# A change to a kernel

A Trainium2 kernel in raw Bass. Each change is traced through the code before it is run; then its result is given, and at the end why.

## The inputs

From the reference program:

~~~python
kernel_name = 'mk_adj_resnorm_d4_adj_r2_c7b944'
~~~

The reference program's inputs, by name, type and shape:

~~~text
x: float32 [4096, 128]
adj: float32 [4096, 4096]
L0_gnn_W_msg: float32 [128, 128]
L0_gnn_b_msg: float32 [128]
L0_gnn_W_ih: float32 [384, 128]
L0_gnn_W_hh: float32 [384, 128]
L0_gnn_b_ih: float32 [384]
L0_gnn_b_hh: float32 [384]
L1_gnn_embed: float32 [128, 128]
L1_gnn_layer: float32 [256, 128]
L1_gnn_embed_bias: float32 [128]
L1_gnn_layer_bias: float32 [128]
L2_gnn_H_v: float32 [128, 1]
L3_gnn_v_node_feats: float32 [4096, 128]
L3_gnn_uv_W1: float32 [128, 128]
L3_gnn_uv_b1: float32 [128]
L3_gnn_uv_W2: float32 [128, 128]
L3_gnn_uv_b2: float32 [128]
L3_gnn_uv_W3: float32 [128, 128]
L3_gnn_uv_b3: float32 [128]
L3_gnn_vu_W1: float32 [128, 128]
L3_gnn_vu_b1: float32 [128]
L3_gnn_vu_W2: float32 [128, 128]
L3_gnn_vu_b2: float32 [128]
L3_gnn_vu_W3: float32 [128, 128]
L3_gnn_vu_b3: float32 [128]
~~~

## The kernel

This version passes the check below. Parts that the changes do not touch are left out, as marked.

~~~python
import concourse.bass as bass
from concourse import mybir
from contextlib import ExitStack
FP32 = mybir.dt.float32
ALU = mybir.AluOpType
ACT = mybir.ActivationFunctionType
AX = mybir.AxisListType
N, F = 4096, 128
P = 128
TILES = N // P
BW = 512
BLOCKS = N // BW
QT = BW // P
CHUNKS = TILES // QT
NEG = -1e9
EPS = 1e-7
MAX_TANH = 1.0 - 1e-6
LN_EPS = 1e-5
SLOPE = 0.01
GRU, HYPER, ATTN, MLP0, ROUNDS = 0, 1, 2, 3, 5
PASSES = MLP0 + ROUNDS
SMALL = {GRU: 6, HYPER: 6, ATTN: 1}
GROUPS, TURN_BUFS = TILES // QT, 4
HALF_ROW = N // 2
LOWEST = -3.0e38
(W_MSG, W_IH, W_HH, W_EMBED, W_TOP, W_BOT, W_UV, W_VU, W_ALL) = (0, 1, 4, 7, 8, 9, 10, 13, 16)
(C_MSG, C_IH, C_HH, C_UV, C_VU, C_ALL) = (0, 1, 4, 7, 9, 11)
R_EMBED, R_LAYER, R_HV, R_UV, R_VU, R_ALL = range(6)
class Steps:
    def __init__(self, engine, sem):
        self.engine, self.sem, self.n = engine, sem, 0
    def count(self, instruction):
        self.n += 1
        instruction.then_inc(self.sem, 1)
    def wait(self):
        self.engine.wait_ge(self.sem, self.n)
    def then(self, instruction):
        self.count(instruction)
        self.wait()
    def restart(self):
        self.engine.sem_clear(self.sem)
        self.n = 0
def small_before(layer, b):
    at = {GRU: 0, HYPER: SMALL[GRU] * BLOCKS, ATTN: (SMALL[GRU] + SMALL[HYPER]) * BLOCKS,
          PASSES - 1: (SMALL[GRU] + SMALL[HYPER] + SMALL[ATTN]) * BLOCKS}[layer]
    return b * SMALL.get(layer, 1) + at
def build(nc, adj, adj_rows, x_nodes, x_feats, weights, columns, rows, out):
    with ExitStack() as ctx:
        def sb(name, *shape):
            return ctx.enter_context(nc.sbuf_tensor(name, [P, *shape], FP32))
        def sem(name):
            return ctx.enter_context(nc.semaphore(name))
        ring = sb("ring", CHUNKS, QT, BW)
        nodes = [sb(f"nodes{i}", TILES, F) for i in range(4)]
        x_in, x_gru, lifted, top_part = nodes
        x_hyper, x_attn = x_gru, lifted
        rounds = [x_attn, x_in, x_gru, x_in, x_gru]
        written = [x_in, x_gru, x_in, x_gru, None]
        xT = sb("xT", N)
        w = sb("w", W_ALL, P)
        cols = sb("cols", C_ALL)
        bias_rz = sb("bias_rz", 2)
        brow = sb("brow", R_ALL, F)
        ident = sb("ident", P)
        ones = sb("ones", P)
        x_sq = sb("x_sq", TILES)
        bias_sq = sb("bias_sq", 2)
        aggT = sb("aggT", BW)
        sqT = sb("sqT", BW)
        t = [sb(f"t{i}", BW) for i in range(6)]
        score_row = xT
        mask = sb("mask", 2, HALF_ROW)
        turned = [sb(f"turned{i}", BW) for i in range(TURN_BUFS)]
        half_max = sb("half_max", 2)
        row_max = sb("row_max", 2, QT)
        minus_max = sb("minus_max", QT)
        half_sum = sb("half_sum", 2, 2, QT)
        stats = sb("stats", QT, 6)
        mv = sb("mv", QT, 2)
# ... lines 80 to 82 left out
        acc = ctx.enter_context(nc.psum_tensor("acc", [P, 2, BW], FP32))
        epi = ctx.enter_context(nc.psum_tensor("epi", [P, 6, BW], FP32))
        e = [epi[:, i, :] for i in range(6)]
        adj_loaded = [sem(f"adj_loaded{c}") for c in range(CHUNKS)]
        adj_used = sem("adj_used")
        params_loaded = sem("params_loaded")
        feats_loaded = sem("feats_loaded")
        consts_ready = sem("consts_ready")
        bias_ready = sem("bias_ready")
        agg_copied = sem("agg_copied")
        mm_done = sem("mm_done")
        act_part = sem("act_part")
        dve_part = sem("dve_part")
# ... lines 96 to 102 left out
        nodes_ready = sem("nodes_ready")
        hidden_lin = sem("hidden_lin")
        score_ready = sem("score_ready")
        masked = sem("masked")
        scaled = sem("scaled")
        logits_ready = sem("logits_ready")
        probs_ready = sem("probs_ready")
        probs_turned = sem("probs_turned")
        turn_copied = sem("turn_copied")
        out_ready, out_stored = sem("out_ready"), sem("out_stored")
        dve_steps, pool_steps = sem("dve_steps"), sem("pool_steps")
        SLOTS = {GRU: 5, HYPER: 2, ATTN: 0}
        def mm_before(p, b):
            per = [SLOTS.get(k, 3) for k in range(PASSES)]
            return b * per[p] + sum(per[:p]) * BLOCKS
        block = ctx.enter_context(nc.Block())
        @block.sync
        def _(sp):
            sp.dma_start(w[:, :, :], weights).then_inc(params_loaded, 16)
            sp.dma_start(cols[:, :], columns).then_inc(params_loaded, 16)
            sp.dma_start(brow[:, :, :].rearrange("p r f -> p (r f)"),
                         rows.to_broadcast([P, R_ALL * F])).then_inc(params_loaded, 16)
            def load(g, b, c, first=False):
                if not first:
                    sp.wait_ge(adj_used, (g - 1) * CHUNKS + c + 1)
                sp.dma_start(ring[:, c, :, :], adj[b, c]).then_inc(adj_loaded[c], 16)
            def load_rows(g, b, c):
                sp.wait_ge(adj_used, (g - 1) * CHUNKS + c + 1)
                sp.dma_start(ring[:, c, :, :].rearrange("p q w -> p (q w)"),
                             adj_rows[b, c // 2, :, c % 2, :]).then_inc(adj_loaded[c], 16)
            sp.dma_start(x_in[:, 0:QT, :], x_nodes[:, 0:QT, :]).then_inc(feats_loaded, 16)
            for c in range(CHUNKS):
                load(0, 0, c, first=True)
                if c == 0:
                    sp.dma_start(x_in[:, QT:, :], x_nodes[:, QT:, :]).then_inc(feats_loaded, 16)
            sp.dma_start(xT[:, :], x_feats).then_inc(feats_loaded, 16)
            for p in range(PASSES):
                with sp.Fori(0 if p else 1, BLOCKS) as b:
                    for c in range(CHUNKS):
                        (load_rows if p == ATTN else load)(b + p * BLOCKS, b, c)
            sp.wait_ge(out_stored, 16 * BLOCKS)
        @block.gpsimd
        def _(pool):
            steps = Steps(pool, pool_steps)
            steps.then(nc.gpsimd.memset(ident[:, :], 0.0))
            nc.gpsimd.affine_select(out=ident[:, :], in_=ident[:, :], compare_op=ALU.not_equal,
                                    fill=1.0, base=0, pattern=[[-1, P]],
                                    channel_multiplier=1).then_inc(consts_ready, 1)
            nc.gpsimd.memset(ones[:, :], 1.0).then_inc(consts_ready, 1)
            def store(b):
                pool.wait_ge(out_ready, b + 1)
                nc.gpsimd.dma_start(out[:, bass.ds(b * QT, QT), :],
                                    top_part[:, bass.ds(b * QT, QT), :]).then_inc(out_stored, 16)
            pool.wait_ge(score_ready, BLOCKS)
            with pool.Fori(0, BLOCKS) as b:
                for k in range(QT):
                    pool.wait_ge(masked, b * QT + (k + 1))
                    half = ring[:, 2 * k + 1, :, :].rearrange("p q w -> p (q w)")
                    nc.gpsimd.tensor_tensor(half, half, score_row[:, HALF_ROW:],
                                            ALU.mult).then_inc(scaled, 1)
            with pool.Fori(0, BLOCKS) as b:
                store(b)
        @block.tensor
        def _(pe):
            def mm(o, lhsT, rhs, start=True, stop=True):
                return nc.tensor.matmul(o, lhsT, rhs, start=start, stop=stop)
            def weight(k):
                return w[:, k, :]
            def gru_msg(b):
                pe.wait_ge(agg_copied, b + 1)
                mm(e[0][:, :], weight(W_MSG), aggT[:, :]).then_inc(mm_done, 1)
            def gru_gates(b):
                pe.wait_ge(act_part, b * 2 + 1)
                feats = xT[:, bass.ds(b * BW, BW)]
                for g in range(2):
                    mm(e[1 + g][:, :], weight(W_IH + g), t[0][:, :], stop=False)
                    mm(e[1 + g][:, :], weight(W_HH + g), feats, start=False)
                mm(e[3][:, :], weight(W_IH + 2), t[0][:, :])
                mm(e[4][:, :], weight(W_HH + 2), feats).then_inc(mm_done, 1)
            def to_nodes(dst, src, done):
                for q in range(QT):
                    last = nc.tensor.transpose(dst[:, q * P:(q + 1) * P],
                                               src[:, q * P:(q + 1) * P], ident[:, :])
                last.then_inc(done, 1)
            def gru_turn(b):
                pe.wait_ge(dve_part, b + 1)
                to_nodes(e[5], t[3], mm_done)
            def gru_turn_back(b):
                pe.wait_ge(ln_out, b + 1)
                to_nodes(e[0], t[4], mm_done)
            def gru_embed(b):
                pe.wait_ge(act_part, b * 2 + 2)
                for k, o in ((W_EMBED, e[1]), (W_TOP, e[2])):
                    for q in range(QT):
                        s = slice(q * P, (q + 1) * P)
                        last = mm(o[:, s], t[5][:, s], weight(k))
                last.then_inc(mm_done, 1)
            def hyper_out(b):
                pe.wait_ge(agg_copied, b + (BLOCKS + 1))
                for q in range(QT):
                    s = slice(q * P, (q + 1) * P)
                    mm(e[0][:, s], aggT[:, s], weight(W_BOT))
                for q in range(QT):
                    last = mm(e[1][:, q:q + 1], sqT[:, q * P:(q + 1) * P], ones[:, 0:1])
                last.then_inc(mm_done, 1)
            def hyper_score(b):
                pe.wait_ge(dve_part, b + (BLOCKS + 1))
                to_nodes(e[2], t[4], mm_done)
            def mlp_slots(r):
                k = (W_UV, W_VU)[r % 2]
                n = r * BLOCKS
                def first(b):
                    pe.wait_ge(agg_copied, b + (MLP0 * BLOCKS + n + 1))
                    mm(e[0][:, :], weight(k), aggT[:, :]).then_inc(mm_done, 1)
                def second(b):
                    pe.wait_ge(dve_part, 2 * b + (2 * BLOCKS + 2 * n + 1))
                    mm(e[1][:, :], weight(k + 1), t[0][:, :]).then_inc(mm_done, 1)
                def third(b):
                    pe.wait_ge(dve_part, 2 * b + (2 * BLOCKS + 2 * n + 2))
                    for q in range(QT):
                        s = slice(q * P, (q + 1) * P)
                        last = mm(e[2][:, s], t[1][:, s], weight(k + 2))
                    last.then_inc(mm_done, 1)
                return {0: first, 2: second, 4: third}
            slots = [{0: gru_msg, 1: gru_gates, 3: gru_turn, 5: gru_turn_back, 6: gru_embed},
                     {0: hyper_out, 6: hyper_score}, {}]
            slots += [mlp_slots(r) for r in range(ROUNDS)]
            def run_slot(p, b, c):
                if c in slots[p]:
                    slots[p][c](b)
            def aggregate(p, value, b, bank, before, first=False):
                g = b + p * BLOCKS
                for c in range(CHUNKS):
                    if p and first:
                        pe.wait_ge(nodes_ready, (p - 1) * BLOCKS + c + 1)
                    pe.wait_ge(adj_loaded[c], g * 16 + 16)
                    for q in range(QT):
                        j = c * QT + q
                        last = mm(acc[:, bank, :], value[:, j, :], ring[:, c, q, :],
                                  start=j == 0, stop=j == TILES - 1)
                    last.then_inc(adj_used, 1)
                    if before:
                        run_slot(*before, c)
            def attend(b, bank):
                def turn(k, g):
                    n = k * GROUPS + g
                    if g % (GROUPS // 2) == 0:
                        pe.wait_ge(probs_ready, b * (2 * QT) + (2 * k + 2 * g // GROUPS + 1))
                    if not (first and n < TURN_BUFS):
                        pe.wait_ge(turn_copied, b * (QT * GROUPS) + (n - TURN_BUFS + 1))
                    row = ring[:, 2 * k:2 * k + 2, :, :].rearrange("p c q w -> p (c q w)")
                    for q in range(QT):
                        j = g * QT + q
                        last = nc.tensor.transpose(e[g % TURN_BUFS][:, q * P:(q + 1) * P],
                                                   row[:, j * P:(j + 1) * P], ident[:, :])
                    last.then_inc(probs_turned, 1)
                def aggregate_group(k, g):
                    n = k * GROUPS + g
                    pe.wait_ge(turn_copied, b * (QT * GROUPS) + (n + 1))
                    for q in range(QT):
                        j = g * QT + q
                        last = mm(acc[:, bank, k * P:(k + 1) * P],
                                  turned[g % TURN_BUFS][:, q * P:(q + 1) * P],
                                  x_hyper[:, j, :], start=j == 0, stop=j == TILES - 1)
                    if g % (GROUPS // 2) == GROUPS // 2 - 1:
                        last.then_inc(adj_used, 1)
                first = isinstance(b, int) and b == 0
                every = [(k, g) for k in range(QT) for g in range(GROUPS)]
                for n, (k, g) in enumerate(every):
                    turn(k, g)
                    if n:
                        aggregate_group(*every[n - 1])
                aggregate_group(*every[-1])
            pe.wait_ge(params_loaded, 48)
            pe.wait_ge(consts_ready, 2)
            pe.wait_ge(feats_loaded, 48)
            for p in range(PASSES):
                value = [x_in, lifted, x_hyper, *rounds][p]
                if p == ATTN:
                    for c in range(CHUNKS):
                        run_slot(HYPER, BLOCKS - 1, c)
                    attend(0, 0)
                    with pe.Fori(0, (BLOCKS - 2) // 2) as i:
                        for k in (1, 2):
                            attend(i * 2 + k, k % 2)
                    attend(BLOCKS - 1, (BLOCKS - 1) % 2)
                    continue
                aggregate(p, value, 0, 0, (p - 1, BLOCKS - 1) if p else None, first=True)
                with pe.Fori(0, (BLOCKS - 2) // 2) as i:
                    for k in (1, 2):
                        aggregate(p, value, i * 2 + k, k % 2, (p, i * 2 + (k - 1)))
                aggregate(p, value, BLOCKS - 1, (BLOCKS - 1) % 2, (p, BLOCKS - 2))
            for c in range(CHUNKS):
                run_slot(PASSES - 1, BLOCKS - 1, c)
        @block.scalar
        def _(act):
            def aggregated(p, b):
                act.wait_ge(adj_used, (b + p * BLOCKS) * CHUNKS + CHUNKS)
            def temps_free(p, b):
                if 0 < p < PASSES - 1:
                    act.wait_ge(nodes_ready, b + p * BLOCKS)
                elif not isinstance(b, int):
                    act.wait_ge(nodes_ready if p == 0 else out_ready, b)
            def small(layer, b, k, func):
                act.wait_ge(small_asked, small_before(layer, b) + k)
                nc.scalar.activation(s_out[:, :], s_in[:, :], func).then_inc(small_done, 1)
            def gru(b):
                aggregated(GRU, b)
                nc.scalar.activation(aggT[:, :], acc[:, b % 2, :], ACT.Copy).then_inc(agg_copied, 1)
                temps_free(GRU, b)
                act.wait_ge(mm_done, mm_before(GRU, b) + 1)
                nc.scalar.activation(t[0][:, :], e[0][:, :], ACT.Relu,
                                     bias=cols[:, C_MSG:C_MSG + 1]).then_inc(act_part, 1)
                act.wait_ge(mm_done, mm_before(GRU, b) + 2)
                for g in range(2):
                    last = nc.scalar.activation(t[1 + g][:, :], e[1 + g][:, :], ACT.Sigmoid,
                                                bias=bias_rz[:, g:g + 1])
                last.then_inc(gate_rz, 1)
                act.wait_ge(gate_lin, b + 1)
                nc.scalar.activation(t[3][:, :], t[1][:, :], ACT.Tanh,
                                     bias=cols[:, C_IH + 2:C_IH + 3]).then_inc(gate_new, 1)
                small(GRU, b, 1, ACT.Sqrt)
                act.wait_ge(ln_out, b + 1)
                nc.scalar.activation(x_gru[:, bass.ds(b * QT, QT), :].rearrange("p q f -> p (q f)"),
                                     t[4][:, :], ACT.Copy)
                act.wait_ge(mm_done, mm_before(GRU, b) + 4)
                nc.scalar.activation(t[5][:, :], e[0][:, :], ACT.Copy).then_inc(act_part, 1)
                act.wait_ge(mm_done, mm_before(GRU, b) + 5)
                nc.scalar.activation(t[0][:, :], e[1][:, :], ACT.Copy).then_inc(w_copied, 1)
                nc.scalar.activation(top_part[:, bass.ds(b * QT, QT), :].rearrange("p q f -> p (q f)"),
                                     e[2][:, :], ACT.Copy).then_inc(top_copied, 1)
                for k, func in enumerate((ACT.Sqrt, ACT.Ln, ACT.Tanh, ACT.Sqrt, ACT.Ln)):
                    small(GRU, b, k + 2, func)
            def hyper(b):
                aggregated(HYPER, b)
                nc.scalar.activation(aggT[:, :], acc[:, b % 2, :], ACT.Copy)
                nc.scalar.activation(sqT[:, :], acc[:, b % 2, :], ACT.Square).then_inc(agg_copied, 1)
                for k, func in enumerate((ACT.Sqrt, ACT.Tanh, ACT.Sqrt, ACT.Ln, ACT.Tanh, ACT.Sqrt)):
                    small(HYPER, b, k + 1, func)
                act.wait_ge(mm_done, mm_before(HYPER, b) + 2)
                nc.scalar.activation(score_row[:, bass.ds(b * BW, BW)], e[2][:, :],
                                     ACT.Copy).then_inc(score_ready, 1)
            def exponentials(b, k, h):
                b, k = (b + 1, 0) if k == QT else (b, k)
                act.wait_ge(logits_ready, b * QT + (k + 1))
                half = ring[:, 2 * k + h, :, :].rearrange("p q w -> p (q w)")
                nc.scalar.activation(half, half, ACT.Exp, bias=minus_max[:, k:k + 1],
                                     accum_out=half_sum[:, b % 2, h, k:k + 1])\
                    .then_inc(probs_ready, 1)
            def attn(b, last=False):
                for k in range(QT):
                    for g in range(GROUPS):
                        act.wait_ge(probs_turned, (b * QT + k) * GROUPS + (g + 1))
                        nc.scalar.activation(turned[g % TURN_BUFS][:, :], e[g % TURN_BUFS][:, :],
                                             ACT.Copy).then_inc(turn_copied, 1)
                        if g in (1, 5) and not (last and k == QT - 1):
                            exponentials(b, k + 1, g // (GROUPS // 2))
                    if k == 1 and not (isinstance(b, int) and b == 0):
                        small(ATTN, b - 1, 1, ACT.Sqrt)
            def mlp(r, b):
                p = MLP0 + r
                aggregated(p, b)
                nc.scalar.activation(aggT[:, :], acc[:, b % 2, :], ACT.Copy).then_inc(agg_copied, 1)
                temps_free(p, b)
                for k in range(2):
                    act.wait_ge(mm_done, mm_before(p, b) + (k + 1))
                    c = (C_UV, C_VU)[r % 2] + k
                    nc.scalar.activation(t[2 + k][:, :], e[k][:, :], ACT.Identity,
                                         bias=cols[:, c:c + 1]).then_inc(hidden_lin, 1)
                if p == PASSES - 1:
                    small(p, b, 1, ACT.Sqrt)
            act.wait_ge(params_loaded, 48)
            act.wait_ge(bias_ready, 1)
            gru(0)
            with act.Fori(1, BLOCKS) as b:
                gru(b)
            with act.Fori(0, BLOCKS) as b:
                hyper(b)
            for h in range(2):
                exponentials(0, 0, h)
            attn(0)
            with act.Fori(1, BLOCKS - 1) as b:
                attn(b)
            attn(BLOCKS - 1, last=True)
            small(ATTN, BLOCKS - 1, 1, ACT.Sqrt)
            for r in range(ROUNDS - 1):
                with act.Fori(0, BLOCKS) as b:
                    mlp(r, b)
            mlp(ROUNDS - 1, 0)
            with act.Fori(1, BLOCKS) as b:
                mlp(ROUNDS - 1, b)
        @block.vector
        def _(dve):
            v = nc.vector
            steps = Steps(dve, dve_steps)
            then = steps.then
            row = [sc[:, k, :] for k in range(24)]
            A, B, C, R, Q = row[:5]
            HALF = slice(0, QT)
            REST = slice(QT, 2 * QT)
            def at(buffer, b):
                return buffer[:, bass.ds(b * QT, QT), :]
            def tiles(x):
                return x[:, :].rearrange("p (q f) -> p q f", q=QT)
            def per_row(x):
                return x.unsqueeze(2).to_broadcast([P, QT, F])
            def per_feature(k):
                return brow[:, k, :].unsqueeze(1).to_broadcast([P, QT, F])
            def tt(o, a, b, op):
                return v.tensor_tensor(o, a, b, op)
            def ts(o, a, s1, s2, op0, op1=None):
                return v.tensor_scalar(o, a, s1, s2, op0, *([op1] if op1 is not None else []))
            def stt(o, a, s, b, op0, op1):
                return v.scalar_tensor_tensor(o, a, s, b, op0, op1)
            def ask(layer, b, k, instruction):
                instruction.then_inc(small_asked, 1)
                dve.wait_ge(small_done, small_before(layer, b) + k)
            def layernorm(y, o, layer, b, k, done):
                for q in range(QT):
                    last = v.bn_stats(stats[:, q, :], y[:, q, :])
                then(last)
                for q in range(QT):
                    last = v.bn_aggr(mv[:, q, :], stats[:, q, :])
                then(last)
                ask(layer, b, k, ts(s_in[:, HALF], mv[:, :, 1], LN_EPS, None, ALU.add))
                then(v.reciprocal(row[5], s_out[:, HALF]))
                for q in range(QT):
                    last = ts(o[:, q, :], y[:, q, :], mv[:, q, 0:1], row[5][:, q:q + 1],
                              ALU.subtract, ALU.mult)
                done(last)
# ... lines 433 to 471 left out
            def moved(y, o, scratch, bias):
                tt(tiles(o), tiles(y), per_row(A), ALU.mult)
                then(tt(tiles(scratch), per_feature(bias), per_row(B), ALU.mult))
                then(tt(o[:, :], o[:, :], scratch[:, :], ALU.add))
            def gru(b):
                feats = xT[:, bass.ds(b * BW, BW)]
                dve.wait_ge(gate_rz, b + 1)
                then(stt(t[1][:, :], e[4][:, :], cols[:, C_HH + 2:C_HH + 3], t[1][:, :],
                         ALU.add, ALU.mult))
                tt(t[1][:, :], t[1][:, :], e[3][:, :], ALU.add).then_inc(gate_lin, 1)
                dve.wait_ge(gate_new, b + 1)
                then(tt(t[1][:, :], feats, t[3][:, :], ALU.subtract))
                then(tt(t[1][:, :], t[1][:, :], t[2][:, :], ALU.mult))
                then(tt(t[1][:, :], t[1][:, :], t[3][:, :], ALU.add))
                tt(t[3][:, :], feats, t[1][:, :], ALU.add).then_inc(dve_part, 1)
                dve.wait_ge(mm_done, mm_before(GRU, b) + 3)
                layernorm(tiles(e[5]), tiles(t[4]), GRU, b, 1, lambda i: i.then_inc(ln_out, 1))
                dve.wait_ge(w_copied, b + 1)
                dve.wait_ge(ln_out, b + 1)
                tt(t[5][:, :], t[4][:, :], t[4][:, :], ALU.mult)
                tt(t[2][:, :], t[0][:, :], t[0][:, :], ALU.mult)
                then(tt(tiles(t[3]), tiles(t[0]), per_feature(R_EMBED), ALU.mult))
                v.tensor_reduce(s_in[:, HALF], tiles(t[5]), AX.X, ALU.add)
                v.tensor_reduce(R, tiles(t[3]), AX.X, ALU.add)
                then(v.tensor_reduce(Q, tiles(t[2]), AX.X, ALU.add))
                v.tensor_copy(x_sq[:, bass.ds(b * QT, QT)], s_in[:, HALF])
                ask(GRU, b, 2, v.tensor_copy(s_in[:, REST], Q))
                norm, root = row[17], row[18]
                ts(norm, s_out[:, HALF], EPS, None, ALU.max)
                then(v.tensor_copy(root, s_out[:, REST]))
                atanh_over(norm, C, GRU, b, 3)
                mobius(t[0], root, 0, GRU, b, 4)
                moved(t[0], t[1], t[2], R_EMBED)
                then(tt(t[2][:, :], t[1][:, :], t[1][:, :], ALU.mult))
                v.tensor_reduce(s_in[:, HALF], tiles(t[2]), AX.X, ALU.add).then_inc(small_asked, 1)
                dve.wait_ge(small_done, small_before(GRU, b) + 5)
                then(ts(norm, s_out[:, HALF], EPS, None, ALU.max))
                atanh_over(norm, C, GRU, b, 6)
                tt(at(lifted, b), tiles(t[1]), per_row(C), ALU.mult).then_inc(nodes_ready, 1)
            def hyper(b):
                dve.wait_ge(mm_done, mm_before(HYPER, b) + 1)
                qa, na, beta, root = row[17], row[18], row[19], row[20]
                v.tensor_copy(qa, e[1][:, 0:QT])
# ... lines 515 to 520 left out
                then(tt(qa, qa, beta, ALU.mult))
                dve.wait_ge(top_copied, b + 1)
                tt(tiles(t[0]), tiles(t[0]), at(top_part, b), ALU.add)
                then(tt(qa, qa, beta, ALU.mult))
# ... lines 525 to 536 left out
                layernorm(tiles(t[1]), tiles(t[2]), HYPER, b, 6, then)
                v.tensor_copy(at(x_hyper, b), tiles(t[2])).then_inc(nodes_ready, 1)
                then(tt(tiles(t[3]), tiles(t[2]), per_feature(R_HV), ALU.mult))
                then(v.tensor_reduce(row[0], tiles(t[3]), AX.X, ALU.add))
                v.tensor_copy(tiles(t[4]), per_row(row[0])).then_inc(dve_part, 1)
            def logits(b, k):
                for h in (1, 0):
                    dve.wait_ge(adj_loaded[2 * k + h], b * 16 + (ATTN * BLOCKS + 1) * 16)
                    half = ring[:, 2 * k + h, :, :].rearrange("p q w -> p (q w)")
                    got = ts(mask[:, h, :], half, 0.0, NEG, ALU.is_equal, ALU.mult)
                    if h:
                        got.then_inc(masked, 1)
                    else:
                        then(got)
                        then(tt(half, half, score_row[:, 0:HALF_ROW], ALU.mult))
                top = row_max[:, b % 2, k:k + 1]
                for h in range(2):
                    half = ring[:, 2 * k + h, :, :].rearrange("p q w -> p (q w)")
                    then(v.tensor_tensor_reduce(
                        out=half, in0=half, in1=mask[:, h, :], scale=1.0, scalar=LOWEST,
                        op0=ALU.add, op1=ALU.max, accum_out=half_max[:, h:h + 1]))
                    if h == 0:
                        dve.wait_ge(scaled, b * QT + (k + 1))
                        then(ts(top, half_max[:, 0:1], 1.0, None, ALU.mult))
                then(ts(top, half_max[:, 1:2], half_max[:, 0:1], None, ALU.max))
                ts(minus_max[:, k:k + 1], row_max[:, b % 2, k:k + 1], -1.0, None,
                   ALU.mult).then_inc(logits_ready, 1)
            def attn_norm(b):
                dve.wait_ge(adj_used, b * CHUNKS + (ATTN * BLOCKS + 1) * CHUNKS)
                total, neighbours = row[17], row[18]
                then(tt(total, half_sum[:, b % 2, 0, :], half_sum[:, b % 2, 1, :], ALU.add))
                ts(neighbours, row_max[:, b % 2, :], NEG, None, ALU.is_gt)
                then(v.reciprocal(total, total))
                then(tt(total, total, neighbours, ALU.mult))
                then(tt(tiles(t[3]), tiles(acc[:, b % 2, :]), per_row(total), ALU.mult))
                tt(tiles(t[3]), tiles(t[3]), at(x_hyper, b), ALU.add).then_inc(agg_copied, 1)
                dve.wait_ge(agg_copied, b + (ATTN * BLOCKS + 1))
                layernorm(tiles(t[3]), at(x_attn, b), ATTN, b, 1,
                          lambda i: i.then_inc(nodes_ready, 1))
            def attn(b, before=None):
                for k in range(QT):
                    logits(b, k)
                    if k == 2 and before is not None:
                        attn_norm(before)
            def leaky(o, x):
                return stt(o, x, SLOPE, x, ALU.mult, ALU.max)
            def mlp(r, b):
                p = MLP0 + r
                for k in range(2):
                    dve.wait_ge(hidden_lin, 2 * b + (2 * r * BLOCKS + k + 1))
                    leaky(t[k][:, :], t[2 + k][:, :]).then_inc(dve_part, 1)
                dve.wait_ge(mm_done, mm_before(p, b) + 3)
                then(tt(tiles(t[4]), tiles(e[2]), per_feature((R_UV, R_VU)[r % 2]), ALU.add))
                if p < PASSES - 1:
                    leaky(at(written[r], b), tiles(t[4])).then_inc(nodes_ready, 1)
                else:
                    then(leaky(t[5][:, :], t[4][:, :]))
                    then(tt(tiles(t[5]), tiles(t[5]), at(x_attn, b), ALU.add))
                    layernorm(tiles(t[5]), at(top_part, b), p, b, 1,
                              lambda i: i.then_inc(out_ready, 1))
            dve.wait_ge(params_loaded, 48)
            v.tensor_tensor(bias_rz[:, :], cols[:, C_IH:C_IH + 2], cols[:, C_HH:C_HH + 2], ALU.add)
            v.memset(s_in[:, :], 1.0)
            for k, r in enumerate((R_EMBED, R_LAYER)):
                then(tt(t[k][:, 0:F], brow[:, r, :], brow[:, r, :], ALU.mult))
                last = v.tensor_reduce(bias_sq[:, k:k + 1], t[k][:, 0:F], AX.X, ALU.add)
            last.then_inc(bias_ready, 1)
            dve.wait_ge(bias_ready, 1)
            dve.wait_ge(feats_loaded, 48)
            with dve.Fori(0, BLOCKS) as b:
                steps.restart()
                gru(b)
            with dve.Fori(0, BLOCKS) as b:
                steps.restart()
                hyper(b)
            dve.wait_ge(score_ready, BLOCKS)
            steps.restart()
            attn(0)
            with dve.Fori(1, BLOCKS) as b:
                steps.restart()
                attn(b, b - 1)
            steps.restart()
            attn_norm(BLOCKS - 1)
            for r in range(ROUNDS):
                with dve.Fori(0, BLOCKS) as b:
                    steps.restart()
                    mlp(r, b)
def kernel(x, adj, L0_gnn_W_msg, L0_gnn_b_msg, L0_gnn_W_ih, L0_gnn_W_hh, L0_gnn_b_ih, L0_gnn_b_hh,
           L1_gnn_embed, L1_gnn_layer, L1_gnn_embed_bias, L1_gnn_layer_bias, L2_gnn_H_v,
           L3_gnn_v_node_feats, L3_gnn_uv_W1, L3_gnn_uv_b1, L3_gnn_uv_W2, L3_gnn_uv_b2,
           L3_gnn_uv_W3, L3_gnn_uv_b3, L3_gnn_vu_W1, L3_gnn_vu_b1, L3_gnn_vu_W2, L3_gnn_vu_b2,
           L3_gnn_vu_W3, L3_gnn_vu_b3):
    import numpy as np
    import concourse.bacc as bacc
    from concourse.bass_utils import run_bass_kernel_spmd
    def a(v):
        return np.asarray(v)
    adj_blocks = a(adj).reshape(BLOCKS, BW, CHUNKS, QT, P).transpose(0, 2, 4, 3, 1)
    adj_rows = a(adj).reshape(BLOCKS, QT, P, 2, HALF_ROW)
    xs = a(x)
    weights = np.concatenate(
        [a(L0_gnn_W_msg).T, a(L0_gnn_W_ih).T, a(L0_gnn_W_hh).T, a(L1_gnn_embed),
         a(L1_gnn_layer)[:F], a(L1_gnn_layer)[F:], a(L3_gnn_uv_W1), a(L3_gnn_uv_W2),
         a(L3_gnn_uv_W3), a(L3_gnn_vu_W1), a(L3_gnn_vu_W2), a(L3_gnn_vu_W3)], axis=1)
    columns = np.stack(
        [a(L0_gnn_b_msg), *a(L0_gnn_b_ih).reshape(3, F), *a(L0_gnn_b_hh).reshape(3, F),
         a(L3_gnn_uv_b1), a(L3_gnn_uv_b2), a(L3_gnn_vu_b1), a(L3_gnn_vu_b2)], axis=1)
    rows = np.concatenate([a(L1_gnn_embed_bias), a(L1_gnn_layer_bias), a(L2_gnn_H_v)[:, 0],
                           a(L3_gnn_uv_b3), a(L3_gnn_vu_b3)])[None, :]
    arrays = {
        "adj": adj_blocks, "adj_rows": adj_rows, "x_nodes": xs.reshape(TILES, P, F).transpose(1, 0, 2),
        "x_feats": xs.T, "weights": weights.reshape(F, W_ALL, P), "columns": columns, "rows": rows,
    }
    arrays = {f"in_{k}": np.ascontiguousarray(v) for k, v in arrays.items()}
    nc = bacc.Bacc("TRN2", target_bir_lowering=False, num_devices=1)
    args = [nc.dram_tensor(k, v.shape, FP32, kind="ExternalInput").ap() for k, v in arrays.items()]
    args.append(nc.dram_tensor("out", (P, TILES, F), FP32, kind="ExternalOutput").ap())
    build(nc, *args)
    r = run_bass_kernel_spmd(nc, [arrays], core_ids=[0])
    return np.ascontiguousarray(np.asarray(r.results[0]["out"]).transpose(1, 0, 2)).reshape(N, F)
~~~

## The check

Each version is built for the chip and then run in the instruction-level simulator with its race detector on. The run must end, and the outputs must be finite and agree with the reference within bounds. A version can fail by a data race, a semaphore race, a deadlock, NaN or inf, wrong values, a read of memory that it has not written, or a refusal by the build. The simulator fills memory that was never written with NaN and refuses most reads of bytes that still belong to an earlier tile.

## Change 1, to the kernel above

~~~diff
--- before.py
+++ after.py
@@ -2,6 +2,7 @@
 from concourse import mybir
 from contextlib import ExitStack
 FP32 = mybir.dt.float32
+FP32R = mybir.dt.float32r
 ALU = mybir.AluOpType
 ACT = mybir.ActivationFunctionType
 AX = mybir.AxisListType
@@ -23,6 +24,8 @@
 GROUPS, TURN_BUFS = TILES // QT, 4
 HALF_ROW = N // 2
 LOWEST = -3.0e38
+HALF_QT, PART_BUFS = QT // 2, 4
+ACT_STAGES, DVE_STAGES = {1: 0, 2: 1, 4: 2, 6: 3}, {2: 0, 4: 1, 6: 2}
 (W_MSG, W_IH, W_HH, W_EMBED, W_TOP, W_BOT, W_UV, W_VU, W_ALL) = (0, 1, 4, 7, 8, 9, 10, 13, 16)
 (C_MSG, C_IH, C_HH, C_UV, C_VU, C_ALL) = (0, 1, 4, 7, 9, 11)
 R_EMBED, R_LAYER, R_HV, R_UV, R_VU, R_ALL = range(6)
@@ -51,12 +54,30 @@
         def sem(name):
             return ctx.enter_context(nc.semaphore(name))
         ring = sb("ring", CHUNKS, QT, BW)
-        nodes = [sb(f"nodes{i}", TILES, F) for i in range(4)]
-        x_in, x_gru, lifted, top_part = nodes
-        x_hyper, x_attn = x_gru, lifted
-        rounds = [x_attn, x_in, x_gru, x_in, x_gru]
-        written = [x_in, x_gru, x_in, x_gru, None]
-        xT = sb("xT", N)
+        def sb_at(name, *shape):
+            tensor = sb(name, *shape)
+            size = 4
+            for n in shape:
+                size *= n
+            return tensor, nc.sbuf_base - size
+        x_in, x_in_at = sb_at("x_in", TILES, F)
+        x_gru, x_gru_at = sb_at("x_gru", TILES, F)
+        x_hyper = x_gru
+        lifted = sb("lifted", TILES, F)
+        x_attn = lifted
+        top_part, top_part_at = sb_at("top_part", TILES, F)
+        xT, xT_at = sb_at("xT", N)
+        work, work_at = sb_at("work", 4, HALF_ROW)
+        def over(name, offset, *shape):
+            return nc.alloc_sbuf_tensor_at(name, [P, *shape], FP32R, offset=offset)
+        split = [(over("value_hi0", x_in_at, TILES, F), over("value_lo0", top_part_at, TILES, F)),
+                 (over("value_hi1", x_gru_at, TILES, F), over("value_lo1", xT_at, TILES, F))]
+        part_size = 4 * HALF_QT * BW
+        adj_hi = [over(f"adj_hi{i}", work_at + i * part_size, HALF_QT, BW)
+                  for i in range(PART_BUFS)]
+        adj_lo = [over(f"adj_lo{i}", work_at + (PART_BUFS + i) * part_size, HALF_QT, BW)
+                  for i in range(PART_BUFS)]
+        result = x_gru
         w = sb("w", W_ALL, P)
         cols = sb("cols", C_ALL)
         bias_rz = sb("bias_rz", 2)
@@ -69,8 +90,8 @@
         sqT = sb("sqT", BW)
         t = [sb(f"t{i}", BW) for i in range(6)]
         score_row = xT
-        mask = sb("mask", 2, HALF_ROW)
-        turned = [sb(f"turned{i}", BW) for i in range(TURN_BUFS)]
+        mask = work[:, 0:2, :]
+        turned = [work[:, 2 + i // QT, (i % QT) * BW:(i % QT + 1) * BW] for i in range(TURN_BUFS)]
         half_max = sb("half_max", 2)
         row_max = sb("row_max", 2, QT)
         minus_max = sb("minus_max", QT)
@@ -86,7 +107,7 @@
         adj_loaded = [sem(f"adj_loaded{c}") for c in range(CHUNKS)]
         adj_used = sem("adj_used")
         params_loaded = sem("params_loaded")
-        feats_loaded = sem("feats_loaded")
+        nodes_loaded, feats_loaded = sem("nodes_loaded"), sem("feats_loaded")
         consts_ready = sem("consts_ready")
         bias_ready = sem("bias_ready")
         agg_copied = sem("agg_copied")
@@ -109,6 +130,8 @@
         probs_ready = sem("probs_ready")
         probs_turned = sem("probs_turned")
         turn_copied = sem("turn_copied")
+        hi_ready = sem("hi_ready")
+        lo_ready = sem("lo_ready")
         out_ready, out_stored = sem("out_ready"), sem("out_stored")
         dve_steps, pool_steps = sem("dve_steps"), sem("pool_steps")
         SLOTS = {GRU: 5, HYPER: 2, ATTN: 0}
@@ -126,20 +149,29 @@
                 if not first:
                     sp.wait_ge(adj_used, (g - 1) * CHUNKS + c + 1)
                 sp.dma_start(ring[:, c, :, :], adj[b, c]).then_inc(adj_loaded[c], 16)
+            def load_again(r, b, c):
+                sp.wait_ge(lo_ready, ((b + r * BLOCKS - 1) * CHUNKS + c + 1) * 2)
+                sp.dma_start(ring[:, c, :, :], adj[b, c]).then_inc(adj_loaded[c], 16)
             def load_rows(g, b, c):
                 sp.wait_ge(adj_used, (g - 1) * CHUNKS + c + 1)
                 sp.dma_start(ring[:, c, :, :].rearrange("p q w -> p (q w)"),
                              adj_rows[b, c // 2, :, c % 2, :]).then_inc(adj_loaded[c], 16)
-            sp.dma_start(x_in[:, 0:QT, :], x_nodes[:, 0:QT, :]).then_inc(feats_loaded, 16)
+            sp.dma_start(x_in[:, 0:QT, :], x_nodes[:, 0:QT, :]).then_inc(nodes_loaded, 16)
             for c in range(CHUNKS):
                 load(0, 0, c, first=True)
                 if c == 0:
-                    sp.dma_start(x_in[:, QT:, :], x_nodes[:, QT:, :]).then_inc(feats_loaded, 16)
+                    sp.dma_start(x_in[:, QT:, :], x_nodes[:, QT:, :]).then_inc(nodes_loaded, 16)
             sp.dma_start(xT[:, :], x_feats).then_inc(feats_loaded, 16)
-            for p in range(PASSES):
+            for p in range(MLP0):
                 with sp.Fori(0 if p else 1, BLOCKS) as b:
                     for c in range(CHUNKS):
                         (load_rows if p == ATTN else load)(b + p * BLOCKS, b, c)
+            for c in range(CHUNKS):
+                load(MLP0 * BLOCKS, 0, c)
+            for r in range(ROUNDS):
+                with sp.Fori(0 if r else 1, BLOCKS) as b:
+                    for c in range(CHUNKS):
+                        load_again(r, b, c)
             sp.wait_ge(out_stored, 16 * BLOCKS)
         @block.gpsimd
         def _(pool):
@@ -152,7 +184,7 @@
             def store(b):
                 pool.wait_ge(out_ready, b + 1)
                 nc.gpsimd.dma_start(out[:, bass.ds(b * QT, QT), :],
-                                    top_part[:, bass.ds(b * QT, QT), :]).then_inc(out_stored, 16)
+                                    result[:, bass.ds(b * QT, QT), :]).then_inc(out_stored, 16)
             pool.wait_ge(score_ready, BLOCKS)
             with pool.Fori(0, BLOCKS) as b:
                 for k in range(QT):
@@ -243,6 +275,26 @@
                     last.then_inc(adj_used, 1)
                     if before:
                         run_slot(*before, c)
+            def aggregate_split(r, b, bank, before, first=False):
+                g = b + (MLP0 + r) * BLOCKS
+                hi, lo = split[r % 2]
+                for c in range(CHUNKS):
+                    if first:
+                        pe.wait_ge(nodes_ready, (MLP0 + r - 1) * BLOCKS + c + 1)
+                    for h in range(2):
+                        pe.wait_ge(lo_ready, ((b + r * BLOCKS) * CHUNKS + c) * 2 + (h + 1))
+                        slot = (2 * c + h) % PART_BUFS
+                        for q in range(HALF_QT):
+                            j = c * QT + h * HALF_QT + q
+                            mm(acc[:, bank, :], hi[:, j, :], adj_hi[slot][:, q, :],
+                               start=j == 0, stop=False)
+                            mm(acc[:, bank, :], hi[:, j, :], adj_lo[slot][:, q, :],
+                               start=False, stop=False)
+                            last = mm(acc[:, bank, :], lo[:, j, :], adj_hi[slot][:, q, :],
+                                      start=False, stop=j == TILES - 1)
+                    last.then_inc(adj_used, 1)
+                    if before:
+                        run_slot(*before, c)
             def attend(b, bank):
                 def turn(k, g):
                     n = k * GROUPS + g
@@ -275,9 +327,9 @@
                 aggregate_group(*every[-1])
             pe.wait_ge(params_loaded, 48)
             pe.wait_ge(consts_ready, 2)
-            pe.wait_ge(feats_loaded, 48)
+            pe.wait_ge(nodes_loaded, 32)
+            pe.wait_ge(feats_loaded, 16)
             for p in range(PASSES):
-                value = [x_in, lifted, x_hyper, *rounds][p]
                 if p == ATTN:
                     for c in range(CHUNKS):
                         run_slot(HYPER, BLOCKS - 1, c)
@@ -287,11 +339,16 @@
                             attend(i * 2 + k, k % 2)
                     attend(BLOCKS - 1, (BLOCKS - 1) % 2)
                     continue
-                aggregate(p, value, 0, 0, (p - 1, BLOCKS - 1) if p else None, first=True)
+                def one(b, bank, before, first=False):
+                    if p < ATTN:
+                        aggregate(p, (x_in, lifted)[p], b, bank, before, first)
+                    else:
+                        aggregate_split(p - MLP0, b, bank, before, first)
+                one(0, 0, (p - 1, BLOCKS - 1) if p else None, first=True)
                 with pe.Fori(0, (BLOCKS - 2) // 2) as i:
                     for k in (1, 2):
-                        aggregate(p, value, i * 2 + k, k % 2, (p, i * 2 + (k - 1)))
-                aggregate(p, value, BLOCKS - 1, (BLOCKS - 1) % 2, (p, BLOCKS - 2))
+                        one(i * 2 + k, k % 2, (p, i * 2 + (k - 1)))
+                one(BLOCKS - 1, (BLOCKS - 1) % 2, (p, BLOCKS - 2))
             for c in range(CHUNKS):
                 run_slot(PASSES - 1, BLOCKS - 1, c)
         @block.scalar
@@ -359,18 +416,31 @@
                             exponentials(b, k + 1, g // (GROUPS // 2))
                     if k == 1 and not (isinstance(b, int) and b == 0):
                         small(ATTN, b - 1, 1, ACT.Sqrt)
-            def mlp(r, b):
+            def mlp(r, b, stage):
                 p = MLP0 + r
-                aggregated(p, b)
-                nc.scalar.activation(aggT[:, :], acc[:, b % 2, :], ACT.Copy).then_inc(agg_copied, 1)
-                temps_free(p, b)
-                for k in range(2):
+                if stage == 0:
+                    aggregated(p, b)
+                    nc.scalar.activation(aggT[:, :], acc[:, b % 2, :],
+                                         ACT.Copy).then_inc(agg_copied, 1)
+                    temps_free(p, b)
+                elif stage < 3:
+                    k = stage - 1
                     act.wait_ge(mm_done, mm_before(p, b) + (k + 1))
                     c = (C_UV, C_VU)[r % 2] + k
                     nc.scalar.activation(t[2 + k][:, :], e[k][:, :], ACT.Identity,
                                          bias=cols[:, c:c + 1]).then_inc(hidden_lin, 1)
-                if p == PASSES - 1:
+                elif p == PASSES - 1:
                     small(p, b, 1, ACT.Sqrt)
+            def round_hi(r, b, before):
+                for c in range(CHUNKS):
+                    act.wait_ge(adj_loaded[c], b * 16 + ((MLP0 + r) * BLOCKS + 1) * 16)
+                    act.wait_ge(adj_used, (b + (MLP0 + r) * BLOCKS) * CHUNKS + (c - 1))
+                    for h in range(2):
+                        part = slice(h * HALF_QT, (h + 1) * HALF_QT)
+                        nc.scalar.activation(adj_hi[(2 * c + h) % PART_BUFS][:, :, :],
+                                             ring[:, c, part, :], ACT.Copy).then_inc(hi_ready, 1)
+                    if c in ACT_STAGES:
+                        before(ACT_STAGES[c])
             act.wait_ge(params_loaded, 48)
             act.wait_ge(bias_ready, 1)
             gru(0)
@@ -384,13 +454,21 @@
             with act.Fori(1, BLOCKS - 1) as b:
                 attn(b)
             attn(BLOCKS - 1, last=True)
-            small(ATTN, BLOCKS - 1, 1, ACT.Sqrt)
-            for r in range(ROUNDS - 1):
-                with act.Fori(0, BLOCKS) as b:
-                    mlp(r, b)
-            mlp(ROUNDS - 1, 0)
-            with act.Fori(1, BLOCKS) as b:
-                mlp(ROUNDS - 1, b)
+            act.wait_ge(adj_used, MLP0 * BLOCKS * CHUNKS)
+            for r in range(ROUNDS):
+                if r == 0:
+                    round_hi(0, 0, lambda n: small(ATTN, BLOCKS - 1, 1, ACT.Sqrt) if n == 1 else None)
+                else:
+                    round_hi(r, 0, lambda n: mlp(r - 1, BLOCKS - 1, n))
+                if r < ROUNDS - 1:
+                    with act.Fori(1, BLOCKS) as b:
+                        round_hi(r, b, lambda n: mlp(r, b - 1, n))
+                else:
+                    round_hi(r, 1, lambda n: mlp(r, 0, n))
+                    with act.Fori(2, BLOCKS) as b:
+                        round_hi(r, b, lambda n: mlp(r, b - 1, n))
+            for stage in range(4):
+                mlp(ROUNDS - 1, BLOCKS - 1, stage)
         @block.vector
         def _(dve):
             v = nc.vector
@@ -561,6 +639,11 @@
                 then(ts(top, half_max[:, 1:2], half_max[:, 0:1], None, ALU.max))
                 ts(minus_max[:, k:k + 1], row_max[:, b % 2, k:k + 1], -1.0, None,
                    ALU.mult).then_inc(logits_ready, 1)
+            def split_value(r, b, x):
+                hi, lo = split[r % 2]
+                then(v.tensor_copy(at(hi, b), tiles(x)))
+                tt(at(lo, b), tiles(x), at(hi, b).bitcast(FP32),
+                   ALU.subtract).then_inc(nodes_ready, 1)
             def attn_norm(b):
                 dve.wait_ge(adj_used, b * CHUNKS + (ATTN * BLOCKS + 1) * CHUNKS)
                 total, neighbours = row[17], row[18]
@@ -571,8 +654,9 @@
                 then(tt(tiles(t[3]), tiles(acc[:, b % 2, :]), per_row(total), ALU.mult))
                 tt(tiles(t[3]), tiles(t[3]), at(x_hyper, b), ALU.add).then_inc(agg_copied, 1)
                 dve.wait_ge(agg_copied, b + (ATTN * BLOCKS + 1))
-                layernorm(tiles(t[3]), at(x_attn, b), ATTN, b, 1,
-                          lambda i: i.then_inc(nodes_ready, 1))
+                layernorm(tiles(t[3]), tiles(t[5]), ATTN, b, 1, then)
+                v.tensor_copy(at(x_attn, b), tiles(t[5]))
+                split_value(0, b, t[5])
             def attn(b, before=None):
                 for k in range(QT):
                     logits(b, k)
@@ -580,20 +664,32 @@
                         attn_norm(before)
             def leaky(o, x):
                 return stt(o, x, SLOPE, x, ALU.mult, ALU.max)
-            def mlp(r, b):
+            def mlp(r, b, stage):
                 p = MLP0 + r
-                for k in range(2):
-                    dve.wait_ge(hidden_lin, 2 * b + (2 * r * BLOCKS + k + 1))
-                    leaky(t[k][:, :], t[2 + k][:, :]).then_inc(dve_part, 1)
+                if stage < 2:
+                    dve.wait_ge(hidden_lin, 2 * b + (2 * r * BLOCKS + stage + 1))
+                    leaky(t[stage][:, :], t[2 + stage][:, :]).then_inc(dve_part, 1)
+                    return
                 dve.wait_ge(mm_done, mm_before(p, b) + 3)
                 then(tt(tiles(t[4]), tiles(e[2]), per_feature((R_UV, R_VU)[r % 2]), ALU.add))
+                then(leaky(t[5][:, :], t[4][:, :]))
                 if p < PASSES - 1:
-                    leaky(at(written[r], b), tiles(t[4])).then_inc(nodes_ready, 1)
+                    split_value(r + 1, b, t[5])
                 else:
-                    then(leaky(t[5][:, :], t[4][:, :]))
                     then(tt(tiles(t[5]), tiles(t[5]), at(x_attn, b), ALU.add))
-                    layernorm(tiles(t[5]), at(top_part, b), p, b, 1,
+                    layernorm(tiles(t[5]), at(result, b), p, b, 1,
                               lambda i: i.then_inc(out_ready, 1))
+            def subtract_hi(r, b, before):
+                for c in range(CHUNKS):
+                    for h in range(2):
+                        n = 2 * c + h
+                        part = slice(h * HALF_QT, (h + 1) * HALF_QT)
+                        dve.wait_ge(hi_ready, (b + r * BLOCKS) * (2 * CHUNKS) + (n + 1))
+                        tt(adj_lo[n % PART_BUFS][:, :, :], ring[:, c, part, :],
+                           adj_hi[n % PART_BUFS][:, :, :].bitcast(FP32),
+                           ALU.subtract).then_inc(lo_ready, 1)
+                    if c in DVE_STAGES:
+                        before(DVE_STAGES[c])
             dve.wait_ge(params_loaded, 48)
             v.tensor_tensor(bias_rz[:, :], cols[:, C_IH:C_IH + 2], cols[:, C_HH:C_HH + 2], ALU.add)
             v.memset(s_in[:, :], 1.0)
@@ -602,7 +698,7 @@
                 last = v.tensor_reduce(bias_sq[:, k:k + 1], t[k][:, 0:F], AX.X, ALU.add)
             last.then_inc(bias_ready, 1)
             dve.wait_ge(bias_ready, 1)
-            dve.wait_ge(feats_loaded, 48)
+            dve.wait_ge(feats_loaded, 16)
             with dve.Fori(0, BLOCKS) as b:
                 steps.restart()
                 gru(b)
@@ -615,12 +711,18 @@
             with dve.Fori(1, BLOCKS) as b:
                 steps.restart()
                 attn(b, b - 1)
+            for r in range(ROUNDS):
+                steps.restart()
+                if r == 0:
+                    subtract_hi(0, 0, lambda n: attn_norm(BLOCKS - 1) if n == 0 else None)
+                else:
+                    subtract_hi(r, 0, lambda n: mlp(r - 1, BLOCKS - 1, n))
+                with dve.Fori(1, BLOCKS) as b:
+                    steps.restart()
+                    subtract_hi(r, b, lambda n: mlp(r, b - 1, n))
             steps.restart()
-            attn_norm(BLOCKS - 1)
-            for r in range(ROUNDS):
-                with dve.Fori(0, BLOCKS) as b:
-                    steps.restart()
-                    mlp(r, b)
+            for stage in range(3):
+                mlp(ROUNDS - 1, BLOCKS - 1, stage)
 def kernel(x, adj, L0_gnn_W_msg, L0_gnn_b_msg, L0_gnn_W_ih, L0_gnn_W_hh, L0_gnn_b_ih, L0_gnn_b_hh,
            L1_gnn_embed, L1_gnn_layer, L1_gnn_embed_bias, L1_gnn_layer_bias, L2_gnn_H_v,
            L3_gnn_v_node_feats, L3_gnn_uv_W1, L3_gnn_uv_b1, L3_gnn_uv_W2, L3_gnn_uv_b2,
~~~

### Trace

1. Diff, in order.
- Adds `FP32R`, `HALF_QT = 2`, `PART_BUFS = 4` and the stage maps.
- Node buffers get recorded offsets. FP32R aliases: `split[0]` is x_in/top_part, `split[1]` is x_gru/xT. `adj_hi` and `adj_lo` lie over `work`. `result = x_gru`.
- `mask` and `turned` become views of `work`.
- `nodes_loaded` is split from `feats_loaded`; `hi_ready` and `lo_ready` are new.
- SP: `load_again` gates ring on `lo_ready`. Pool stores `result`.
- PE: `aggregate_split`, three matmuls per tile into acc.
- ACT: staged `mlp`, `round_hi`. DVE: `split_value`, staged `mlp`, `subtract_hi`, attn_norm(7) moved.

2. Space in bytes. ring 65536, four node buffers 65536, xT 16384, work 32768, w 8192, brow 2560, ident and ones 1024, aggT and sqT 4096, t 12288: 208384. Printed small tensors come to roughly 450; sc, s_in and s_out are not printed, but their uses imply about 450 more. That is near 209300 against about 212992 usable, so some 3.7 KB remain.

3. Overlay geometry. A part is 4*2*512 = 4096 bytes and eight make 32768, exactly `work`. adj_hi covers bytes 0 to 16383 (mask); adj_lo covers 16384 to 32767 (turned is the first half). `nc.sbuf_base - size` gives the start if the allocator grows upward without padding; all four node sizes, xT and work are large powers of two, so padding does not enter.

4. Operand legality. Both matmul operands are FP32R, 512 columns, one bank. Every FP32R byte read by PE is written under an FP32R name: ACT Copy to adj_hi, DVE subtract to adj_lo, tensor_copy to hi, subtract to lo. The bitcasts to FP32 keep the width. `start=j == 0` is only on the first of three matmuls, so the bank's `has_written` bits are cleared once; this matches the Trainium skill's PSUM page on `first_mm`. Numerically hi*hi + hi*lo + lo*hi drops only lo*lo.

5. Startup. x_in posts 16+16 on nodes_loaded and xT 16 on feats_loaded. PE waits 32 and 16; DVE waits 16 and reads only xT early. Each wait needs its semaphore's full total, so the partial-increment hazard in the skill's DMA page does not arise.

6. Entry to round 0. Can adj_hi overwrite mask, or adj_lo overwrite turned, too early? ACT waits `adj_used, MLP0 * BLOCKS * CHUNKS` = 192, the last attend matmul. That matmul follows the exponentials, which follow logits_ready, issued after the last mask read. DVE writes adj_lo only after hi_ready, which inherits the wait. Closed.

7. Ring traffic. `load(24, 0, c)` waits adj_used 184+c+1, reached as the last attention rows are consumed. Load count is 24 before it, so `adj_loaded` must reach 25*16 = 400; ACT waits (3*8+1)*16 = 400. For r=0, b=1, c=0 load_again waits lo_ready (0+0+1)*2 = 2: both DVE halves have read, and each followed the ACT read through hi_ready. For r=4, b=7, c=7 it waits (38*8+8)*2 = 624, of 640 produced overall. PE no longer reads ring there.

8. Part slots. Chunk c uses 2c and 2c+1 mod 4. ACT before chunk c waits adj_used g*8+c-1, so chunk c-2 is consumed. For c=0 that is chunk 6 of the previous block, slots 0 and 1, matching. DVE's read of adj_hi preceded lo_ready, which PE waited on, and DVE's rewrite of adj_lo inherits the same order.

9. Does the staging deadlock? Block g with mlp of g-1:
- PE chunk 0 posts adj_used, then `first` waits agg_copied. ACT posts that after hi of chunk 1, which needs only adj_used g*8; `aggregated` also needs only g*8. Runs.
- ACT chunk 2 needs chunk 0 used; stage 1 waits mm 1, posted. DVE stage 0 after chunk 2 gives dve_part.
- PE slot 2 issues `second`. ACT chunk 4 needs chunk 2 used, posted before that slot; stage 2 waits mm 2. DVE stage 1 after chunk 4; PE slot 4 `third`; DVE stage 2 after chunk 6.
- ACT stage 3 after chunk 6 waits small_asked from that DVE stage, whose inputs need nothing later from ACT.
No cycle.

10. Round boundaries. Round 1, block 0, chunk 7 waits nodes_ready 3*8+8 = 32. The 32nd comes from mlp(0,7) stage 2 after DVE chunk 6, needing PE only through slot 4. Round 0: attn_norm(7) runs after DVE chunk 2 and posts the 24th; ACT's `small(ATTN, 7)` sits at stage 1 after its own chunk 2, so DVE's hi_ready 5 and 6 are already given. PE chunk 7 then proceeds.

11. Could agg_copied be met by the wrong increment? DVE waits 24 in attn_norm(7). ACT's next increment, number 25, follows `aggregated(3, 0)` = adj_used 200, whose chunk 7 needs nodes_ready 24, posted after DVE's wait. Closed. dve_part starts at 16 and the formulas are unchanged.

12. Value buffers. split_value(0,b) writes x_in and top_part; x_in's readers ended with GRU and top_part's with HYPER. split_value(1,b) writes x_gru and xT during round 0's mlp, after attn_norm(7), the last reader of x_hyper, and after the final score_row reads (`scaled` was waited for). Later rounds write the pair read one round earlier, which PE has finished before the current mm_done. Final rows go to x_gru, last read by round 3; round 4 reads x_in and top_part. x_attn stays in lifted until the last residual.

13. temps_free. Its last branch tests `not isinstance(b, int)`, and mlp(4, 7) now passes the int 7. Is t[2] or t[3] overwritten while DVE reads block 6? The out_ready wait is gone for this call. However PE issued `first(7)` after `third(6)`, which waited dve_part for both leaky reads of block 6. ACT waits mm_done of `first(7)` before writing t[2]. Only leaky reads t[2] and t[3], so the order holds without the wait. mlp(4,0): `aggregated(7,0)` follows nodes_ready 56, also ordered.

14. PSUM. ACT reads the bank of block b at stage 0 in block b+1; PE rewrites that bank in block b+2, whose lo_ready follows ACT's later hi. attn_norm(7) reads bank 1 while PE fills bank 0; round 0 block 1 needs lo_ready above 16, after it. e[0] and e[1] are rewritten after hidden_lin passed to dve_part; e[2] after the next block's stage 1, which DVE issues behind its e[2] read and its waits.

15. DVE read-after-write. leaky to t[5] is under `then`; layernorm in attn_norm uses `then` before the x_attn copy and split_value; the hi copy is under `then` before the subtract reads it. restart occurs with every counted step already waited for.

16. Tail. ACT runs stages 0 to 3 and DVE 0 to 2 for block 7, and PE runs the slots for c 0 to 7. out_ready reaches 8, the stores post 128. atanh_over, hyper and mobius are partly left out; nothing judged rests on them.

17. Forecast: no fault found. The riskiest new access is the t[2] write in mlp(4,7) without out_ready, closed by `pe.wait_ge(dve_part, 2 * b + (2 * BLOCKS + 2 * n + 2))` before the preceding `third`. Residual doubt lies in the explicit-offset allocation and FP32R handling by the builder.

Verdict before the run: it passes the check (chance of passing: 82 in 100).

### Result

The version passed the check.

## Why change 1 passed

A near version failed with a data race:

~~~text
RaceCondition: Single-core race (core 0)
WRITE(adj_lo1_58) without proper synchronization with prior op READ(work) which is PE instruction #2833, but this WRITE is only synchronized with PE instructions through #2832.
Prior Instruction I-2888 :  PE Matmult wait:S[turn_copied]>=255 out=[dt.float32@acc_set+896:[[1024, 128], [1, 128]]] in=[dt.float32@x_gru_set+3072:[[4096, 128], [1, 128]], dt.float32@work_set+5120:[[8192, 128], [1, 128]]] start_tensor_calc=False stop_tensor_calc=False tile_size=(128, 128) tile_position=(0, 0) 
[cut]
~~~

From that version to this one:

~~~diff
--- before.py
+++ after.py
@@ -455,7 +455,8 @@
                 attn(b)
             attn(BLOCKS - 1, last=True)
+            act.wait_ge(adj_used, MLP0 * BLOCKS * CHUNKS)
             for r in range(ROUNDS):
                 if r == 0:
-                    round_hi(0, 0, lambda n: small(ATTN, BLOCKS - 1, 1, ACT.Sqrt) if n == 0 else None)
+                    round_hi(0, 0, lambda n: small(ATTN, BLOCKS - 1, 1, ACT.Sqrt) if n == 1 else None)
                 else:
                     round_hi(r, 0, lambda n: mlp(r - 1, BLOCKS - 1, n))
~~~

The easiest place to break is the entry to round 0, where the split parts take over `work` while attention still uses it. `turned[2]` begins at element 2*2048 + 2*512 = 5120 of `work`, byte 20480. `adj_lo[1]` begins at 16384 + 4096 = 20480.

The near version lacked `act.wait_ge(adj_used, MLP0 * BLOCKS * CHUNKS)`. The wait in `round_hi` for c = 0 asks only 192 - 1 = 191, met at k = 3, g = 3. Its last `probs_turned` wait covers the transposes of g = 7, which PE issues before `aggregate_group(3, 6)`. That group's matmuls, and those of g = 7, stay unordered.

The message names this: `turn_copied` 7*32 + 31 = 255, `x_gru` at 24*128 = 3072, `acc` at 512 + 384 = 896, `work` at 5120. #2832 is likely the last transpose of g = 7.

The added wait asks for 192, posted by the last matmul of the last group. DVE inherits it through `hi_ready`. The rule, that a write needs an order after the earlier read of its bytes, comes from the message.

The same edit moves `small` from `n == 0` to `n == 1`. At 0, ACT would stop after chunk 1 with `hi_ready` at 4. DVE needs 5 and 6 before `attn_norm(BLOCKS - 1)`: a cycle by the code, not run to that point.

On a chip. No chip run of this version is shown, and a pass in the simulator leaves that open.

The trace in hindsight. The forecast was right. Step 6 decided it: it asked whether `adj_lo` could overwrite `turned` and closed on the wait for 192, the line missing in the near version. Step 10 closed the other half of the edit, noting that `hi_ready` 5 and 6 are given before `small`. Step 8 covers the `c - 1` waits between parts, but those alone would not protect this entry.

Step 17 ranks the `t[2]` write as riskiest, while the near run points to step 6.

The result settles, for build and simulator, the doubts over explicit offsets, space and FP32R operands. Step 2 rested partly on inferred sizes of `sc`, `s_in` and `s_out`; step 3 assumed how the allocator grows.

To carry over. When new buffers are laid over an old work area, check that the first writer waits for the last reader of the old phase; a ring-style wait that lags by one count can let it in early. When work is staged between two engines, also check that neither waits on a stage whose inputs it has yet to post.
